# A change to a kernel

A Trainium2 kernel in Tile for eight cores. Each change is traced through the code before it is run; then its result is given, and at the end why.

## The inputs

From the reference program:

~~~python
kernel_name = 'mk_seq_preln_d1_jaxref_r4_11a00e'
~~~

The reference program's inputs, by name, type and shape, before any split over the cores:

~~~text
L0_attn_x: bfloat16 [2, 2048, 1024]
L0_attn_Wq_d: bfloat16 [1024, 12]
L0_attn_bq_d: bfloat16 [12]
L0_attn_W_qk: bfloat16 [12, 128]
L0_attn_b_qk: bfloat16 [128]
L0_attn_Wkv_d: bfloat16 [1024, 4]
L0_attn_bkv_d: bfloat16 [4]
L0_attn_Wv_u: bfloat16 [4, 1024]
L0_attn_bv_u: bfloat16 [1024]
L0_attn_Wo: bfloat16 [1024, 1024]
L0_attn_bo: bfloat16 [1024]
L0_ffn_lora_A: bfloat16 [8, 16, 1024]
L0_ffn_lora_B: bfloat16 [8, 1024, 16]
L0_ffn_W: bfloat16 [1024, 1024]
L0_ffn_bias: bfloat16 [1024]
L0_ffn_lora_weights: bfloat16 [8]
~~~

## The kernel

This version passes the check below. Lines that stand in the diff are not repeated here, as marked.

~~~python
from contextlib import ExitStack
import numpy as np
import ml_dtypes
import concourse.bass as bass
from concourse import mybir
F32 = mybir.dt.float32
BF = mybir.dt.bfloat16
I16 = mybir.dt.int16
I32 = mybir.dt.int32
AF = mybir.ActivationFunctionType
OP = mybir.AluOpType
AX = mybir.AxisListType
ALPHA, GAMMA, FIT = 0.50390625, 0.25, 0.7535041
SAFE_SCORE = 70.0
ALL = [list(range(8))]
CORES = ("core_a", "core_b", "hbm")
bf = ml_dtypes.bfloat16
def input_shard_spec():
    return {
        "L0_attn_x": ("core_a", ("core_b", "hbm"), None),
        "L0_ffn_W": (None, CORES),
        "L0_ffn_lora_A": (None, None, CORES),
    }
def _constants():
    shift = round(-128.0 * np.log2(FIT) * 4) / 4
    c1 = np.zeros((128, 300), np.float32)
    c1[:, 0:128] = np.eye(128)
    selk = c1[0:5, 128:256]
    for j in range(4):
        for l in range(4):
            selk[1 + l, 32 * j + l] = 0.5 if j < 3 else 64.0
        selk[0, 32 * j + 4] = 1.0 if j < 3 else 184.0
    selk[0, 96 + 5] = 16256.0
    selk[0, 96 + 6] = 0.6640625
    selk[0, 96 + 7] = shift
    for l in range(4):
        c1[l, 256 + l] = 2.0
    c1[4, 260:288] = 1.0
    c1 = c1.astype(bf)
    f = np.zeros((128, 5), np.float32)
    f[:, 0] = 1.0
    f[96:100, 0] = 1.0 / np.log(2.0)
# ... lines 43 to 60 stand in the diff
        ps = es.enter_context(tc.tile_pool(name="ps", bufs=1, space=bass.MemoryType.PSUM))
        es.enter_context(tc.manual_schedule())
        def bank(tag, dt=F32, n=1, bufs=1):
            w = 512 * n * (1 if dt == F32 else 2)
            return ps.tile([128, w], dt, tag=tag, bufs=bufs, name="ps" + tag)
        def psA(dt=F32):
            return bank("A", dt, 2, 2)
        def psD(dt=F32):
            return bank("D", dt, 1, 2)
        def psV(dt=F32):
            return bank("V", dt)
        def psE(dt=F32):
            return bank("E", dt)
        ACT.preload_act_table_set("natural_log_exp_and_others")
        bsel = nc.tensor.partition_id() // 4
        x_sb = [cp.tile([128, 1024], BF, name=f"x{t}") for t in range(4)]
        c1 = cp.tile([128, 300], BF, name="c1")
        ident = c1[:, 0:128]
        selk = c1[0:5, 128:256]
# ... lines 80 to 212 stand in the diff
        with tc.collective(replica_groups=ALL, shared_outs=[knall[:]], sems=1) as cc:
# ... lines 214 to 280 stand in the diff
        weff = cp.tile([128, 8, 1024], BF, name="weff")
        wcomb = cp.tile([128, 1024], BF, name="wcomb")
        brow = cp.tile([1, 1024], BF, name="brow")
        hold = {}
        def w_bt():
            coef = cp.tile([128, 1], F32, name="coef")
            POOL.tensor_scalar(coef[:], coefb[:], 2.0, None, OP.mult)
            POOL.tensor_scalar(a_s[:], a_sb[:], coef[:], None, OP.mult)
            p = psE(BF)
            for c in range(8):
                PE.transpose(p[:, c * 128 : (c + 1) * 128], b2[:, c, :, :].rearrange("p n r -> p (n r)"), ident)
            DVE.tensor_copy(bt[:].rearrange("k (p c) -> k c p", c=8), p[:].rearrange("k (c p) -> k c p", c=8))
        def w_eff(h):
            p = psE()
            for q in range(4):
                PE.matmul(p[:, q * 128 : (q + 1) * 128], w_sb[:, h * 4 + q, :], ident, start=(q == 0), stop=False,
                          skip_group_check=True)
            PE.matmul(p[:], a_s[:], bt[:, h * 512 : (h + 1) * 512], start=False, stop=True, skip_group_check=True)
            DVE.tensor_copy(wsh[:, h * 512 : (h + 1) * 512], p[:])
        def w_gather():
            with tc.collective(replica_groups=ALL, shared_outs=[weff[:]], sems=1) as cc:
                (recv,) = cc.sems
                cc.remote_dma_broadcast_einops(weff[:], wsh[:], remote_sem=recv, repeat="R p f -> S p R f")
                cc.wait_inc(recv, 16, acquire=[weff[:]])
        def w_vb():
            p = psE(BF)
            for c in range(8):
                PE.transpose(p[:, c * 4 : c * 4 + 4], wv_sb[:, c * 128 : (c + 1) * 128], ident[0:4, 0:4])
            wvt = cp.tile([128, 8, 4], BF, name="wvt")
            DVE.tensor_copy(wvt[:], p[:, 0:32].rearrange("p (c l) -> p c l", c=8))
            for a in range(2):
                w4 = wvb[:, 528 * a : 528 * a + 640].rearrange("p (j s) -> p j s", s=160)
                for h in range(4):
                    POOL.tensor_scalar(w4[:, :, h * 4 : h * 4 + 4], wvt[:, a * 4 : a * 4 + 4, :], maskb[:, h : h + 1],
                                       None, OP.mult)
        def w_comb(h, q):
            if q == 0:
                hold["p"] = psE()
            p = hold["p"]
            for c in range(q * 2, q * 2 + 2):
                PE.matmul(p[:], wvb[:, c * 128 : (c + 1) * 128], wo_sb[:, c, h * 512 : (h + 1) * 512],
                          start=(c == 0), stop=(c == 7))
            if q == 3:
                DVE.tensor_copy(wcomb[:, h * 512 : (h + 1) * 512], p[:])
        def w_brow(h, q):
            if q == 0:
                hold["p"] = psE()
            p = hold["p"]
            for c in range(q * 2, q * 2 + 2):
                PE.matmul(p[0:1, :], bv_sb[:, c : c + 1], wo_sb[:, c, h * 512 : (h + 1) * 512],
                          start=(c == 0), stop=(c == 7))
# ... lines 332 to 404 stand in the diff
        cur = {}
        def scores(m):
            tt, s = m // 24, m % 24
            A = psA()
            units = [((2 * s + u) // 3, (2 * s + u) % 3) for u in range(2)]
            for u, (kc, j) in enumerate(units):
                PE.matmul(A[:, u * 512 : (u + 1) * 512], kf[32 * j : 32 * j + 32, kc * 128 : (kc + 1) * 128],
                          qf[32 * j : 32 * j + 32, tt, :], start=True, stop=True)
            for kc in range(16):
                if dstep(tt, kc) == s:
                    D = psD()
                    PE.matmul(D[:], kf[96:128, kc * 128 : (kc + 1) * 128], qf[96:128, tt, :], start=True, stop=True)
                    if kc % 2 == 0:
                        cur["u"] = wk.tile([128, 2, 512], I16, name="u", tag="u", bufs=3)
                    DVE.tensor_scalar(cur["u"][:, kc % 2, :], D[:], 0.0, None, OP.max)
                    if kc % 2 == 1:
                        expd(tt, kc // 2)
            P = wk.tile([128, 1024], BF, name="P", tag="P", bufs=13)
            ACT.activation(P[:], A[:], AF.Exp)
            Ps[m] = (P, units)
        def dstep(tt, kc):
            return kc * 3 // 2 if tt < T - 1 else kc * 5 // 4
        def expd(tt, q):
            u = cur["u"][:].rearrange("p k f -> p (k f)")
            z = wk.tile([128, 1024], I16, name="z", tag="z", bufs=3)
            e = wk.tile([128, 1024], I16, name="e", tag="e", bufs=6)
            d = wk.tile([128, 1024], BF, name="d", tag="d", bufs=6)
            DVE.tensor_scalar(z[:], u, 127, 0x3F80, OP.bitwise_and, OP.bitwise_or)
            DVE.tensor_scalar(e[:], u, -128, None, OP.bitwise_and)
            POOL.tensor_tensor(d[:], u.bitcast(BF), z[:].bitcast(BF), OP.mult)
            Ds[tt, q] = (e, d)
        def av(m):
            tt, s = m // 24, m % 24
            if s == 0:
                V[tt] = psV()
            v = V[tt]
            q = s // 3
            e, d = Ds[tt, q]
# ... lines 443 to 458 stand in the diff
            DVE.transpose(vt[:].rearrange("p c l -> p (c l)"), V[tt][:])
            DVE.reciprocal(rec[:], vt[:, :, 4])
            DVE.tensor_tensor(ctx[:].rearrange("p t h l -> p h t l"),
# ... lines 462 to 474 stand in the diff
                if f:
                    f()
                    busy = True
            done = 0
            while queue and (queue[0][1] <= m or m >= N) and done < (1 if busy else 2):
                k, _ = queue.pop(0)
                av(k)
# ... lines 482 to 494 stand in the diff
        for f in bg:
            if f:
                f()
~~~

## The check

Each version is built for the chip and then run in the instruction-level simulator with its race detector on. The run must end, and the outputs must be finite and agree with the reference within bounds. A version can fail by a data race, a semaphore race, a deadlock, NaN or inf, wrong values, a read of memory that it has not written, or a refusal by the build. The simulator fills memory that was never written with NaN and refuses most reads of bytes that still belong to an earlier tile. Tile gives a tile its slot at its first write; tiles of one tag take their slots in the order in which the code first writes them, while other ready work may be reordered; a deadlock over slots is found when the kernel is built.

## Change 1, to the kernel above

~~~diff
--- before.py
+++ after.py
@@ -43,18 +43,21 @@
     for h in range(4):
         f[32 * h : 32 * h + 32, 1 + h] = 1.0
     c1[:, 288:298] = f.view(np.uint16).view(bf)
-    wqc = np.zeros((13, 8, 4, 32), np.float32)
-    wqc[12, :, :, 5] = 1.0
-    wqc[12, :, :, 7] = 1.0
-    return c1, wqc.reshape(13, 1024).astype(bf)
+    wqc = np.zeros((128, 8, 4, 32), np.float32)
+    for g in range(1, 4):
+        wqc[32 * g + 12, :, :, 5] = 1.0
+        wqc[32 * g + 12, :, :, 7] = 1.0
+    pair = np.tile(np.eye(64, dtype=np.float32) / 1024, (2, 2))
+    return c1, wqc.reshape(128, 1024).astype(bf), pair
 def kernel(tc, ins, outs):
     nc = tc.nc
     PE, ACT, DVE, POOL = nc.tensor, nc.scalar, nc.vector, nc.gpsimd
-    c1_np, wqc_np = _constants()
+    c1_np, wqc_np, pair_np = _constants()
     c_1 = nc.inline_tensor(c1_np, name="c_1")
     c_wq = nc.inline_tensor(wqc_np, name="c_wq")
+    c_pair = nc.inline_tensor(pair_np, name="c_pair")
     x_d = ins["L0_attn_x"].rearrange("a s d -> (a s) d")
-    out_d = outs[0].rearrange("b s d -> (b s) d").rearrange("(c t p) f -> t p c f", c=8, t=4, p=128)
+    out_d = outs[0].rearrange("b s d -> (b s) d").rearrange("(c t p) (h f) -> t h p c f", c=8, t=8, p=64, h=2)
     with ExitStack() as es:
         cp = es.enter_context(tc.tile_pool(name="const", bufs=1))
         wk = es.enter_context(tc.tile_pool(name="work", bufs=2))
@@ -80,133 +83,119 @@
         selv = c1[0:32, 256:288]
         qsc = c1[:, 288:290].bitcast(F32)
         maskb = c1[:, 290:298].bitcast(F32)
-        wd = cp.tile([128, 8, 17], BF, name="wd")
+        wd = cp.tile([128, 8, 18], BF, name="wd")
         bd = cp.tile([128, 17], BF, name="bd")
-        wqk = cp.tile([13, 128], BF, name="wqk")
-        wq = cp.tile([13, 8, 4, 32], BF, name="wq")
+        wqk = cp.tile([128, 128], BF, name="wqk")
+        wq = cp.tile([128, 8, 4, 32], BF, name="wq")
+        POOL.memset(wd[:, :, 12:13], 0.0)
+        POOL.memset(wd[:, :, 17:18], 1.0 / 1024)
+        POOL.memset(bd[:, 12:13], 1.0)
+        POOL.memset(wqk[:], 0.0)
         nc.sync.dma_start(out=x_sb[0][:], in_=x_d[0:128, :])
         ACT.dma_start(out=c1[:], in_=c_1[:, :])
+        ACT.dma_start(out=wd[:, :, 0:12], in_=ins["L0_attn_Wq_d"].rearrange("(p c) n -> p c n", p=128))
+        ACT.dma_start(out=wd[:, :, 13:17], in_=ins["L0_attn_Wkv_d"].rearrange("(p c) n -> p c n", p=128))
         nc.sync.dma_start(out=x_sb[1][:], in_=x_d[128:256, :])
-        ACT.dma_start(out=wd[:, :, 0:12], in_=ins["L0_attn_Wq_d"].rearrange("(c p) n -> p c n", p=128))
         nc.sync.dma_start(out=x_sb[2][:], in_=x_d[256:384, :])
-        ACT.dma_start(out=wd[:, :, 12:16], in_=ins["L0_attn_Wkv_d"].rearrange("(c p) n -> p c n", p=128))
         nc.sync.dma_start(out=x_sb[3][:], in_=x_d[384:512, :])
         nc.sync.dma_start(out=bd[:, 0:12], in_=ins["L0_attn_bq_d"][None, :].broadcast_to([128, 12]))
         nc.sync.dma_start(out=bd[:, 13:17], in_=ins["L0_attn_bkv_d"][None, :].broadcast_to([128, 4]))
+        wqk_g = wqk[32:128, :].rearrange("(g k) n -> g k n", k=32)
+        nc.sync.dma_start(out=wqk_g[:, 0:12, :], in_=ins["L0_attn_W_qk"][None, :, :].broadcast_to([3, 12, 128]))
+        nc.sync.dma_start(out=wqk_g[:, 12, :], in_=ins["L0_attn_b_qk"][None, :].broadcast_to([3, 128]))
         nc.sync.dma_start(out=wq[:].rearrange("k h j r -> k (h j r)"), in_=c_wq[:, :])
-        nc.sync.dma_start(out=wqk[0:12, :], in_=ins["L0_attn_W_qk"][:, :])
-        nc.sync.dma_start(out=wqk[12:13, :], in_=ins["L0_attn_b_qk"][None, :])
-        w_sb = cp.tile([128, 8, 128], BF, name="w_sb")
-        nc.sync.dma_start(out=w_sb[:], in_=ins["L0_ffn_W"].rearrange("(c p) d -> p c d", p=128))
-        a_sb = cp.tile([128, 128], BF, name="a_sb")
-        nc.sync.dma_start(out=a_sb[:], in_=ins["L0_ffn_lora_A"].rearrange("n r d -> (n r) d"))
-        coefb = cp.tile([128, 1], BF, name="coefb")
-        nc.sync.dma_start(out=coefb[:], in_=ins["L0_ffn_lora_weights"][:, None].broadcast_to([8, 16]))
-        b_sb = cp.tile([128, 8, 128], BF, name="b_sb")
-        nc.sync.dma_start(out=b_sb[:], in_=ins["L0_ffn_lora_B"].rearrange("n (p c) r -> p n (c r)", p=128))
-        wo_sb = wk.tile([128, 8, 1024], BF, name="wo_sb", tag="ev")
-        nc.sync.dma_start(out=wo_sb[:], in_=ins["L0_attn_Wo"].rearrange("(c p) d -> p c d", p=128))
-        wv_sb = cp.tile([4, 1024], BF, name="wv_sb")
-        nc.sync.dma_start(out=wv_sb[:], in_=ins["L0_attn_Wv_u"][:, :])
-        bv_sb = cp.tile([128, 8], BF, name="bv_sb")
-        nc.sync.dma_start(out=bv_sb[:], in_=ins["L0_attn_bv_u"].rearrange("(c p) -> p c", p=128))
-        bo_sb = cp.tile([1, 1024], BF, name="bo_sb")
-        nc.sync.dma_start(out=bo_sb[:], in_=ins["L0_attn_bo"][None, :])
-        fb = cp.tile([128, 1024], BF, name="fb")
-        nc.sync.dma_start(out=fb[:], in_=ins["L0_ffn_bias"][None, :].broadcast_to([128, 1024]))
         eps = cp.tile([128, 1], F32, name="eps")
         POOL.memset(eps[:], 1e-5)
         onesd = cp.tile([128, 128], BF, name="onesd")
         POOL.memset(onesd[:], 1.0 / 1024)
-        POOL.memset(wd[:, :, 16:17], 1.0 / 1024)
+        wdc = cp.tile([128, 8, 18], BF, name="wdc")
+        POOL.memset(wdc[:, :, 17:18], 1.0 / 1024)
+        cb = cp.tile([128, 4, 128], BF, name="cb")
+        POOL.memset(cb[:], 0.0)
         ones = cp.tile([128, 128], BF, name="ones")
         POOL.memset(ones[:], 1.0)
-        cb = cp.tile([128, 4, 17], BF, name="cb")
-        POOL.memset(cb[:, :, 12:13], 1.0)
-        wvb = cp.tile([128, 1168], BF, name="wvb")
-        POOL.memset(wvb[:], 0.0)
         ss = cp.tile([128, 4], F32, name="ss")
         junk = cp.tile([128, 1024], BF, name="junk")
-        xT = [wk.tile([128, 8, 128], BF, name="xT", tag=("x1T" if t < 2 else "x1c")) for t in range(4)]
+        xT = [wk.tile([128, 8, 128], BF, name="xT", tag="P", bufs=13) for t in range(4)]
         pm = psE()
-        wdc = cp.tile([128, 8, 17], BF, name="wdc")
         cps = psV()
+        def down(t):
+            for c in range(8):
+                PE.matmul(cps[:, t * 32 : t * 32 + 18], xT[t][:, c, :], wdc[:, c, :], start=(c == 0), stop=(c == 7))
         for t in range(4):
             tr = (psD, psD, psA, psA)[t](BF)
+            xv = x_sb[t][:].rearrange("p (k c) -> p c k", c=8)
             for c in range(8):
-                PE.transpose(tr[:, c * 128 : (c + 1) * 128], x_sb[t][:, c * 128 : (c + 1) * 128], ident)
+                PE.transpose(tr[:, c * 128 : (c + 1) * 128], xv[:, c, :], ident)
             if t == 0:
                 for c in range(8):
-                    PE.matmul(pm[:, 0:17], onesd[:], wd[:, c, :], start=(c == 0), stop=(c == 7))
+                    PE.matmul(pm[:, 0:17], onesd[:], wd[:, c, 0:17], start=(c == 0), stop=(c == 7))
             ACT.activation(junk[:], x_sb[t][:], AF.Square, accum_out=ss[:, t : t + 1])
             DVE.tensor_copy(xT[t][:].rearrange("p c t -> p (c t)"), tr[:, 0:1024])
             if t == 0:
-                DVE.tensor_tensor(wdc[:, :, 0:16], wd[:, :, 0:16],
-                                  pm[:, None, 0:16].broadcast_to([128, 8, 16]), OP.subtract)
-                POOL.tensor_copy(wdc[:, :, 16:17], wd[:, :, 16:17])
+                DVE.tensor_tensor(wdc[:, :, 0:17], wd[:, :, 0:17],
+                                  pm[:, None, 0:17].broadcast_to([128, 8, 17]), OP.subtract)
             if t >= 1:
-                for s in ([0, 1] if t == 1 else [t]):
-                    for c in range(8):
-                        PE.matmul(cps[:, s * 32 : s * 32 + 17], xT[s][:, c, :], wdc[:, c, :],
-                                  start=(c == 0), stop=(c == 7))
+                down(t - 1)
+        down(3)
         for a in range(2):
             POOL.tensor_copy(wq[:, a * 4 : a * 4 + 4, :, 0:4],
                              wqk[:].rearrange("k (a j b l) -> k a b j l", a=2, j=4, b=4)[:, a])
-        wsq = cp.tile([13, 128], BF, name="wsq")
+        wsq = cp.tile([128, 128], BF, name="wsq")
         POOL.tensor_tensor(wsq[:], wqk[:], wqk[:], OP.mult)
         cv = cps[:, 0:128].rearrange("p (t n) -> p t n", t=4)
+        mm = cp.tile([128, 4], F32, name="mm")
         mu = cp.tile([128, 4], F32, name="mu")
-        DVE.tensor_copy(mu[:], cv[:, :, 16])
-        m2 = cp.tile([128, 4], F32, name="m2")
-        DVE.tensor_tensor(m2[:], mu[:], mu[:], OP.mult)
         var = cp.tile([128, 4], F32, name="var")
-        DVE.scalar_tensor_tensor(var[:], ss[:], 1.0 / 1024, m2[:], OP.mult, OP.subtract)
         r1 = cp.tile([128, 4], F32, name="r1")
+        cf = cp.tile([128, 4, 17], F32, name="cf")
+        DVE.tensor_copy(mu[:], cv[:, :, 17])
+        DVE.tensor_tensor(mm[:], mu[:], mu[:], OP.mult)
+        DVE.scalar_tensor_tensor(var[:], ss[:], 1.0 / 1024, mm[:], OP.mult, OP.subtract)
         ACT.activation(r1[:], var[:], AF.Ln, bias=eps[:])
         ACT.activation(r1[:], r1[:], AF.Exp, scale=-0.5)
-        cf = cp.tile([128, 4, 16], F32, name="cf")
-        DVE.tensor_tensor(cf[:], cv[:, :, 0:16], r1[:, :, None].broadcast_to([128, 4, 16]), OP.mult)
-        DVE.tensor_tensor(cb[:, :, 13:17], cf[:, :, 12:16], bd[:, None, 13:17].broadcast_to([128, 4, 4]), OP.add)
-        DVE.tensor_tensor(cb[:, :, 0:12], cf[:, :, 0:12], bd[:, None, 0:12].broadcast_to([128, 4, 12]), OP.add)
-        pk = psD(BF)
-        for t in range(4):
-            PE.transpose(pk[0:5, t * 128 : (t + 1) * 128], cb[:, t, 12:17], ident)
+        DVE.tensor_tensor(cf[:], cv[:, :, 0:17], r1[:, :, None].broadcast_to([128, 4, 17]), OP.mult)
+        DVE.tensor_tensor(cb[:, :, 0:5], cf[:, :, 12:17], bd[:, None, 12:17].broadcast_to([128, 4, 5]), OP.add)
+        DVE.tensor_tensor(cb[:, :, 32:128].rearrange("p t (g n) -> p t g n", g=3)[:, :, :, 0:13],
+                          cf[:, :, None, 0:13].broadcast_to([128, 4, 3, 13]),
+                          bd[:, None, None, 0:13].broadcast_to([128, 4, 3, 13]), OP.add)
         pq = psD(BF)
         for t in range(4):
-            PE.transpose(pq[0:13, t * 128 : (t + 1) * 128], cb[:, t, 0:13], ident)
-        km = cp.tile([5, 512], BF, name="km")
-        DVE.tensor_copy(km[:], pk[0:5, 0:512])
+            PE.transpose(pq[:, t * 128 : (t + 1) * 128], cb[:, t, :], ident)
+        cq = cp.tile([128, 512], BF, name="cq")
+        DVE.tensor_copy(cq[:], pq[:, 0:512])
         kall = cp.tile([5, 8, 512], BF, name="kall")
         with tc.collective(replica_groups=ALL, shared_outs=[kall[:]], sems=1) as cc:
             (recv,) = cc.sems
-            cc.remote_dma_broadcast_einops(kall[:], km[:], remote_sem=recv, repeat="R p f -> S p R f")
+            cc.remote_dma_broadcast_einops(kall[:], cq[0:5, :], remote_sem=recv, repeat="R p f -> S p R f")
             cc.wait_inc(recv, 16, acquire=[kall[:]])
-        cq = cp.tile([13, 512], BF, name="cq")
-        ACT.copy(cq[:], pq[0:13, 0:512])
-        sqc = cp.tile([128, 4, 17], F32, name="sqc")
-        DVE.tensor_tensor(sqc[:], cb[:], cb[:], OP.mult)
+        qf = cp.tile([128, 8, 512], BF, name="qf")
+        def q_mm(dsts):
+            for hb in range(8):
+                for g, (tt, dst) in enumerate(dsts):
+                    r = slice(32 + 32 * g, 45 + 32 * g)
+                    PE.matmul(dst[:, hb * 64 : (hb + 1) * 64], wq[r, hb, :, :].rearrange("k j r -> k (j r)"),
+                              cq[r, tt * 64 : (tt + 1) * 64], start=(hb == 0), stop=(hb == 7), skip_group_check=True)
+        qa, qb = psA(), psA()
+        qd, qd2, qe, qv_ = psD(), psD(), psE(), psV()
+        q_mm([(0, qa[:, 0:512]), (1, qa[:, 512:1024]), (4, qd)])
+        ACT.activation(qf[:, 0:2, :].rearrange("p a f -> p (a f)"), qa[:], AF.Copy, scale=qsc)
+        DVE.tensor_scalar(qf[:, 4, :], qd[:], qsc, None, OP.mult)
+        sqc = cp.tile([128, 4, 45], F32, name="sqc")
         nr = cp.tile([128, 2, 4], F32, name="nr")
-        DVE.tensor_reduce(nr[:, 0, :], sqc[:, :, 0:13], AX.X, OP.add)
-        DVE.tensor_reduce(nr[:, 1, :], sqc[:, :, 13:17], AX.X, OP.add)
         nrm = cp.tile([128, 2], BF, name="nrm")
+        DVE.tensor_tensor(sqc[:], cb[:, :, 0:45], cb[:, :, 0:45], OP.mult)
+        DVE.tensor_reduce(nr[:, 0, :], sqc[:, :, 32:45], AX.X, OP.add)
+        DVE.tensor_reduce(nr[:, 1, :], sqc[:, :, 1:5], AX.X, OP.add)
         DVE.tensor_reduce(nrm[:], nr[:], AX.X, OP.max)
-        pn = psE()
-        PE.matmul(pn[0:1, 0:128], ones[0:13, 0:1], wsq[:], start=True, stop=True)
+        q_mm([(2, qb[:, 0:512]), (3, qb[:, 512:1024]), (5, qd2)])
+        PE.matmul(qe[0:1, 0:128], ones[32:45, 0:1], wsq[32:45, :], start=True, stop=True)
         for s in range(2):
-            PE.matmul(pn[0:1, 128 + s * 128 : 256 + s * 128], nrm[:, s : s + 1], ident, start=True, stop=True)
-        qf = cp.tile([128, 8, 512], BF, name="qf")
-        def q_mm(tt, dst):
-            for hb in range(8):
-                PE.matmul(dst[:, hb * 64 : (hb + 1) * 64], wq[:, hb, :, :].rearrange("k j r -> k (j r)"),
-                          cq[:, tt * 64 : (tt + 1) * 64], start=(hb == 0), stop=(hb == 7), skip_group_check=True)
-        for g in range(2):
-            pa = psA()
-            q_mm(2 * g, pa[:, 0:512])
-            q_mm(2 * g + 1, pa[:, 512:1024])
-            ACT.activation(qf[:, 2 * g : 2 * g + 2, :].rearrange("p a f -> p (a f)"), pa[:], AF.Copy, scale=qsc)
+            PE.matmul(qe[0:1, 128 + s * 128 : 256 + s * 128], nrm[:, s : s + 1], ident, start=True, stop=True)
+        ACT.activation(qf[:, 2:4, :].rearrange("p a f -> p (a f)"), qb[:], AF.Copy, scale=qsc)
         sm = cp.tile([1, 8], F32, name="sm")
         wn = cp.tile([1, 32], F32, name="wn")
-        DVE.tensor_reduce(sm[:, 0:2], pn[0:1, 128:384].rearrange("p (s f) -> p s f", s=2), AX.X, OP.max)
+        DVE.tensor_reduce(sm[:, 0:2], qe[0:1, 128:384].rearrange("p (s f) -> p s f", s=2), AX.X, OP.max)
         kn = cp.tile([1, 2], BF, name="kn")
         DVE.tensor_copy(kn[:], sm[:, 1:2].broadcast_to([1, 2]))
         knall = cp.tile([1, 8, 2], BF, name="knall")
@@ -214,67 +203,86 @@
             (recv2,) = cc.sems
             cc.remote_dma_broadcast_einops(knall[:], kn[:], remote_sem=recv2, repeat="R p f -> S p R f")
             cc.wait_inc(recv2, 16, acquire=[knall[:]])
-        DVE.tensor_reduce(wn[:], pn[0:1, 0:128].rearrange("p (h l) -> p h l", l=4), AX.X, OP.add)
+        DVE.tensor_reduce(wn[:], qe[0:1, 0:128].rearrange("p (h l) -> p h l", l=4), AX.X, OP.add)
         DVE.tensor_reduce(sm[:, 2:3], wn[:], AX.X, OP.max)
         DVE.tensor_tensor(sm[:, 3:4], sm[:, 2:3], sm[:, 0:1], OP.mult)
+        DVE.tensor_scalar(qf[:, 5, :], qd2[:], qsc, None, OP.mult)
         kf = cp.tile([128, 2048], BF, name="kf")
-        for g in range(2):
-            pa = psA()
-            for s in range(2):
-                PE.matmul(pa[:, s * 512 : (s + 1) * 512], selk, kall[:, bass.ds(bsel * 4 + 2 * g + s, 1), :],
-                          start=True, stop=True)
-            if g == 0:
-                ACT.copy(kf[:, 0:1024], pa[:])
+        ka, kb = psA(), psA()
+        for g in range(4):
+            dst = (ka, kb)[g // 2][:, (g % 2) * 512 : (g % 2) * 512 + 512]
+            PE.matmul(dst, selk, kall[:, bass.ds(bsel * 4 + g, 1), :], start=True, stop=True)
+            if g % 2 == 0:
+                ACT.copy(kf[:, g * 512 : (g + 1) * 512], dst)
             else:
-                DVE.tensor_copy(kf[:, 1024:2048], pa[:])
+                DVE.tensor_copy(kf[:, g * 512 : (g + 1) * 512], dst)
+        qe2 = psE()
+        q_mm([(6, qe2), (7, qv_)])
+        DVE.tensor_scalar(qf[:, 6, :], qe2[:], qsc, None, OP.mult)
+        ACT.activation(qf[:, 7, :], qv_[:], AF.Copy, scale=qsc)
         flag = cp.tile([1, 1], I32, name="flag")
         DVE.tensor_reduce(sm[:, 4:5], knall[:].rearrange("p r f -> p (r f)"), AX.X, OP.max)
         DVE.tensor_scalar(flag[:], sm[:, 4:5], sm[:, 3:4], 4.0 * SAFE_SCORE * SAFE_SCORE, OP.mult, OP.is_gt)
-        def q_rest(tt):
-            pd = psD()
-            q_mm(tt, pd)
-            DVE.tensor_scalar(qf[:, tt, :], pd[:], qsc, None, OP.mult)
-        for tt in range(4, 8):
-            q_rest(tt)
+        need = nc.values_load(flag[:], min_val=0, max_val=1)
+        with tc.If(need):
+            qall = qf[:].rearrange("p a f -> p (a f)")
+            with tc.For_i(0, 64) as i:
+                qs = wk.tile([128, 64], BF, name="qs")
+                DVE.tensor_copy(qs[:], qall[:, bass.ds(i * 64, 64)])
+                mx = wk.tile([64, 4, 4], F32, name="mx")
+                for j in range(4):
+                    rows = slice(32 * j, 32 * j + 4)
+                    for g in range(2):
+                        pa = psA()
+                        for s in range(2):
+                            PE.matmul(pa[0:64, s * 512 : (s + 1) * 512], qs[rows, :],
+                                      kf[rows, (2 * g + s) * 512 : (2 * g + s + 1) * 512], start=True, stop=True)
+                        DVE.tensor_reduce(mx[:, j, g : g + 1], pa[0:64, :], AX.X, OP.max)
+                    DVE.tensor_tensor(mx[:, j, 2:3], mx[:, j, 0:1], mx[:, j, 1:2], OP.max)
+                z4 = wk.tile([64, 128], BF, name="z4")
+                DVE.memset(z4[:], 0.0)
+                DVE.tensor_scalar(z4[:, 4:128:32], mx[:, :, 2], -1.0, None, OP.mult)
+                DVE.tensor_scalar(z4[:, 100:101], mx[:, 3, 2:3], -np.log(2.0) / 128, None, OP.mult)
+                DVE.tensor_copy(z4[:, 102:103], z4[:, 100:101])
+                pd = psD()
+                PE.matmul(pd[:, 0:64], z4[:], ident[0:64, 0:64], start=True, stop=True)
+                DVE.tensor_tensor(qall[:, bass.ds(i * 64, 64)], qs[:], pd[:, 0:64], OP.add)
         v_act = cp.tile([128, 16, 32], BF, name="v_act")
         v_al = cp.tile([128, 16, 32], BF, name="v_al")
         v_ga = cp.tile([128, 16, 32], BF, name="v_ga")
-        pv = psE()
-        for c in range(16):
-            PE.matmul(pv[:, c * 32 : (c + 1) * 32], kf[0:32, c * 128 : (c + 1) * 128], selv,
-                      start=(c == 0), stop=(c == 15), skip_group_check=True)
-        DVE.tensor_copy(v_act[:].rearrange("p c l -> p (c l)"), pv[:])
-        DVE.tensor_scalar(v_al[:], v_act[:], ALPHA, None, OP.mult)
-        DVE.tensor_scalar(v_ga[:], v_act[:], GAMMA, None, OP.mult)
-        need = nc.values_load(flag[:], min_val=0, max_val=1)
-        with tc.If(need):
-            qv = qf[:].rearrange("p a (h s) -> p a h s", h=8)
-            for t in range(4):
-                mx = wk.tile([128, 4, 8], F32, name="mx")
-                for j in range(4):
-                    for hb in range(8):
-                        part = wk.tile([128, 2], F32, name="part")
-                        qs = wk.tile([128, 128], BF, name="qs")
-                        rows = slice(32 * j, 32 * j + 4)
-                        DVE.tensor_copy(qs[rows, :].rearrange("p (a s) -> p a s", a=2), qv[rows, 2 * t : 2 * t + 2, hb, :])
-                        for g in range(2):
-                            pa = psA()
-                            for s in range(2):
-                                PE.matmul(pa[:, s * 512 : (s + 1) * 512], qs[rows, :],
-                                          kf[rows, (2 * g + s) * 512 : (2 * g + s + 1) * 512], start=True, stop=True)
-                            DVE.tensor_reduce(part[:, g : g + 1], pa[:], AX.X, OP.max)
-                        DVE.tensor_reduce(mx[:, j, hb : hb + 1], part[:], AX.X, OP.max)
-                z4 = wk.tile([128, 8, 128], BF, name="z4")
-                POOL.memset(z4[:], 0.0)
-                for j in range(4):
-                    DVE.tensor_scalar(z4[:, :, 32 * j + 4], mx[:, j, :], -1.0 if j < 3 else -np.log(2.0) / 128, None,
-                                      OP.mult)
-                DVE.tensor_copy(z4[:, :, 102], z4[:, :, 100])
-                for hb in range(8):
-                    pd = psD()
-                    PE.matmul(pd[:, 0:128], z4[:, hb, :], ident, start=True, stop=True)
-                    DVE.tensor_tensor(qv[:, 2 * t : 2 * t + 2, hb, :], qv[:, 2 * t : 2 * t + 2, hb, :],
-                                      pd[:, 0:128].rearrange("p (a s) -> p a s", a=2), OP.add)
+        def v_feat():
+            pv = psE()
+            for c in range(16):
+                PE.matmul(pv[:, c * 32 : (c + 1) * 32], kf[0:32, c * 128 : (c + 1) * 128], selv,
+                          start=(c == 0), stop=(c == 15), skip_group_check=True)
+            DVE.tensor_copy(v_act[:].rearrange("p c l -> p (c l)"), pv[:])
+            DVE.tensor_scalar(v_al[:], v_act[:], ALPHA, None, OP.mult)
+            DVE.tensor_scalar(v_ga[:], v_act[:], GAMMA, None, OP.mult)
+        w_sb = cp.tile([128, 8, 128], BF, name="w_sb")
+        a_sb = cp.tile([128, 128], BF, name="a_sb")
+        coefb = cp.tile([128, 1], BF, name="coefb")
+        b_sb = cp.tile([128, 8, 128], BF, name="b_sb")
+        wo_sb = cp.tile([128, 8, 1024], BF, name="wo_sb")
+        wv_sb = cp.tile([4, 1024], BF, name="wv_sb")
+        bv_sb = cp.tile([128, 8], BF, name="bv_sb")
+        bo_sb = cp.tile([1, 1024], BF, name="bo_sb")
+        fb = cp.tile([128, 512], BF, name="fb")
+        x2 = cp.tile([128, 8, 512], BF, name="x2")
+        pair = cp.tile([128, 128], F32, name="pair")
+        POOL.tensor_copy(w_sb[0:1, 0, 0:1], knall[0:1, 0, 0:1])
+        nc.sync.dma_start(out=w_sb[:], in_=ins["L0_ffn_W"].rearrange("(c p) d -> p c d", p=128))
+        nc.sync.dma_start(out=a_sb[:], in_=ins["L0_ffn_lora_A"].rearrange("n r d -> (n r) d"))
+        nc.sync.dma_start(out=coefb[:], in_=ins["L0_ffn_lora_weights"][:, None].broadcast_to([8, 16]))
+        nc.sync.dma_start(out=b_sb[:], in_=ins["L0_ffn_lora_B"].rearrange("n (p c) r -> p n (c r)", p=128))
+        nc.sync.dma_start(out=wv_sb[:], in_=ins["L0_attn_Wv_u"][:, :])
+        nc.sync.dma_start(out=wo_sb[:], in_=ins["L0_attn_Wo"].rearrange("(c p) d -> p c d", p=128))
+        nc.sync.dma_start(out=bv_sb[:], in_=ins["L0_attn_bv_u"].rearrange("(c p) -> p c", p=128))
+        nc.sync.dma_start(out=bo_sb[:], in_=ins["L0_attn_bo"][None, :])
+        nc.sync.dma_start(out=pair[:], in_=c_pair[:, :])
+        nc.sync.dma_start(out=fb[:], in_=ins["L0_ffn_bias"].rearrange("(h f) -> h f", h=2)[:, None, :].broadcast_to([2, 64, 512]))
+        x_h = x_d.rearrange("(t p) (h f) -> h p t f", p=64, h=2)
+        for h in range(2):
+            nc.sync.dma_start(out=x2[h * 64 : h * 64 + 64], in_=x_h[h])
         bt = cp.tile([128, 1024], BF, name="bt")
         a_s = cp.tile([128, 128], BF, name="a_s")
         wsh = cp.tile([128, 1024], BF, name="wsh")
@@ -332,73 +340,75 @@
             if q == 3:
                 DVE.tensor_tensor(brow[:, h * 512 : (h + 1) * 512], p[0:1, :], bo_sb[:, h * 512 : (h + 1) * 512], OP.add)
         b2 = cp.tile([128, 8, 8, 16], BF, name="b2")
-        POOL.tensor_copy(b2[:].rearrange("p c n r -> p n c r"), b_sb[:].rearrange("p n (c r) -> p n c r", c=8))
-        bg = [None] * 4 + [w_bt, None, lambda: w_eff(0), lambda: w_eff(1), w_gather, w_vb, None, None]
+        wvb = cp.tile([128, 1168], BF, name="wvb")
+        def w_pre():
+            POOL.memset(wvb[:], 0.0)
+            POOL.tensor_copy(b2[:].rearrange("p c n r -> p n c r"), b_sb[:].rearrange("p n (c r) -> p n c r", c=8))
+        bg = [None, v_feat] + [None] * 8 + [w_pre] + [None] * 3 + [w_bt] + [None] * 3 + [lambda: w_eff(0), None, None]
+        bg += [lambda: w_eff(1), None, None, w_gather, w_vb, None, None, None]
         for f in (w_comb, w_brow):
             for h in range(2):
                 for q in range(4):
                     bg.append(lambda f=f, h=h, q=q: f(h, q))
-        evs = {}
-        ctxTs = {}
-        def epilogue(t, p0, p1):
-            n = p1 - p0
-            r = slice(p0, p1)
-            x1 = wk.tile([128, 1024], BF, name="x1")
-            x1c = wk.tile([128, 1024], BF, name="x1c", tag="x1c")
-            xb = wk.tile([128, 1024], BF, name="xb")
-            ms = wk.tile([128, 2], F32, name="ms")
-            x1T = wk.tile([128, 8, 128], BF, name="x1T", tag="x1T")
-            st = wk.tile([128, 8], F32, name="st")
-            osb = wk.tile([128, 1024], BF, name="osb")
+                bg += [None, None]
+        def epilogue(t, ctxT):
+            x1 = wk.tile([128, 512], BF, name="x1")
+            x1c = wk.tile([128, 512], BF, name="x1c")
+            xb = wk.tile([128, 512], BF, name="xb")
+            x1T = wk.tile([128, 4, 128], BF, name="x1T")
+            st = wk.tile([128, 4], F32, name="st")
+            osb = wk.tile([128, 512], BF, name="osb")
             gj = wk.tile([128, 128], F32, name="gj")
-            ctxT = ctxTs[t]
-            def e3(h):
-                sl = slice(h * 512, (h + 1) * 512)
+            def e3():
                 p = psE()
-                PE.matmul(p[r, :], ctxT[:, r], wcomb[:, sl], start=True, stop=False)
-                PE.matmul(p[r, :], ones[0:1, 0:n], brow[:, sl], start=False, stop=True)
-                DVE.scalar_tensor_tensor(x1[r, sl], p[r, :], 1.0, x_sb[t][r, sl], OP.mult, OP.add,
-                                         accum_out=ms[r, h : h + 1])
-                POOL.tensor_tensor(xb[r, sl], x1[r, sl], fb[r, sl], OP.add)
+                for h in range(2):
+                    PE.matmul(p[h * 64 : h * 64 + 64, :], ctxT[:], wcomb[:, h * 512 : (h + 1) * 512],
+                              start=True, stop=False, skip_group_check=True)
+                for h in range(2):
+                    PE.matmul(p[h * 64 : h * 64 + 64, :], ones[0:1, 0:64], brow[:, h * 512 : (h + 1) * 512],
+                              start=False, stop=True, skip_group_check=True)
+                DVE.scalar_tensor_tensor(x1[:], p[:], 1.0, x2[:, t, :], OP.mult, OP.add, accum_out=st[:, 0:1])
+                POOL.tensor_tensor(xb[:], x1[:], fb[:], OP.add)
             def e4():
-                DVE.tensor_scalar(st[r, 0:1], ms[r, 0:1], ms[r, 1:2], 1.0 / 1024, OP.add, OP.mult)
-                DVE.tensor_scalar(x1c[r, :], x1[r, :], st[r, 0:1], None, OP.subtract)
+                p = psE()
+                PE.matmul(p[:, 0:1], pair[:], st[:, 0:1], start=True, stop=True)
+                DVE.tensor_scalar(x1c[:], x1[:], p[:, 0:1], None, OP.subtract)
             def e4b():
                 p = psE(BF)
-                for c in range(8):
-                    PE.transpose(p[:, c * 128 : c * 128 + n], x1c[r, c * 128 : (c + 1) * 128], ident[r, r])
-                DVE.tensor_copy(x1T[:, :, 0:n], p[:].rearrange("p (c t) -> p c t", c=8)[:, :, 0:n])
+                for c in range(4):
+                    PE.transpose(p[:, c * 128 : (c + 1) * 128], x1c[:, c * 128 : (c + 1) * 128], ident)
+                DVE.tensor_copy(x1T[:].rearrange("p c t -> p (c t)"), p[:, 0:512])
             def e5():
                 p = psE()
-                for c in range(8):
-                    PE.matmul(p[r, 0:n], x1T[:, c, 0:n], x1T[:, c, 0:n], start=(c == 0), stop=(c == 7))
-                DVE.tensor_tensor_reduce(gj[r, 0:n], p[r, 0:n], ident[r, r], 1.0 / 1024, 0.0, OP.mult, OP.add,
-                                         st[r, 3:4])
-                ACT.activation(st[r, 5:6], st[r, 3:4], AF.Ln, bias=eps[r, :])
-                ACT.activation(st[r, 6:7], st[r, 5:6], AF.Exp, scale=-0.5)
-            def e7(h, q):
-                sl = slice(h * 512, (h + 1) * 512)
+                for c in range(4):
+                    PE.matmul(p[:, 0:128], x1T[:, c, :], x1T[:, c, :], start=(c == 0), stop=(c == 3))
+                DVE.tensor_tensor_reduce(gj[:], p[:, 0:128], ident, 1.0, 0.0, OP.mult, OP.add, st[:, 1:2])
+            def e6():
+                p = psE()
+                PE.matmul(p[:, 0:1], pair[:], st[:, 1:2], start=True, stop=True)
+                ACT.activation(st[:, 2:3], p[:, 0:1], AF.Ln, bias=eps[:])
+                ACT.activation(st[:, 3:4], st[:, 2:3], AF.Exp, scale=-0.5)
+            def e7(q):
                 if q == 0:
                     hold["f"] = psE()
                 p = hold["f"]
                 for c in range(q * 2, q * 2 + 2):
-                    PE.matmul(p[r, :], x1T[:, c, 0:n], weff[:, c, sl], start=(c == 0), stop=(c == 7))
+                    for h in range(2):
+                        PE.matmul(p[h * 64 : h * 64 + 64, :], x1T[:, c % 4, (c // 4) * 64 : (c // 4) * 64 + 64],
+                                  weff[:, c, h * 512 : (h + 1) * 512], start=(c == 0), stop=(c == 7),
+                                  skip_group_check=True)
                 if q == 3:
-                    DVE.scalar_tensor_tensor(osb[r, sl], p[r, :], st[r, 6:7], xb[r, sl], OP.mult, OP.add)
+                    DVE.scalar_tensor_tensor(osb[:], p[:], st[:, 3:4], xb[:], OP.mult, OP.add)
             def e8():
-                if p0 == 0:
-                    evs[t] = wk.tile([128, 8, 1024], BF, name="ev", tag="ev")
-                ev = evs[t]
-                with tc.collective(replica_groups=ALL, shared_outs=[ev[r]], sems=1) as cc:
+                ev = wk.tile([128, 8, 512], BF, name="ev", bufs=3)
+                with tc.collective(replica_groups=ALL, shared_outs=[ev[:]], sems=1) as cc:
                     (recv,) = cc.sems
-                    cc.remote_dma_broadcast_einops(ev[r], osb[r, :], remote_sem=recv, repeat="R p f -> S p R f")
-                    cc.wait_inc(recv, 16, acquire=[ev[r]])
-                nc.sync.dma_start(out=out_d[t][r], in_=ev[r])
-            steps = [lambda: e3(0), None, lambda: e3(1), None, e4, None, e4b, None, e5]
-            for h in range(2):
-                for q in range(4):
-                    steps.append(lambda h=h, q=q: e7(h, q))
-            return steps + [None, e8]
+                    cc.remote_dma_broadcast_einops(ev[:], osb[:], remote_sem=recv, repeat="R p f -> S p R f")
+                    cc.wait_inc(recv, 16, acquire=[ev[:]])
+                for h in range(2):
+                    nc.sync.dma_start(out=out_d[t, h], in_=ev[h * 64 : h * 64 + 64])
+            return [None, None, e3, None, e4, None, e4b, None, e5, None, e6] + [
+                lambda q=q: e7(q) for q in range(4)] + [None, e8]
         LAG = 9
         T = 8
         Ps, Ds, V = {}, {}, {}
@@ -443,16 +453,14 @@
             work = []
             for h, x, w in ((0, e, v_al), (0, d, v_ga), (1, e, v_al), (1, d, v_ga)):
                 work.append((3, w[:, 2 * q + h, :], x[:].bitcast(BF)[:, h * 512 : (h + 1) * 512]))
-            dv = (work[0:1], work[1:3], work[3:4])[s % 3]
+            dv = ([], work[0:2], work[2:4])[s % 3]
             P, units = Ps.pop(m)
             mm = dv[0:1] + [(j, v_act[:, kc, :], P[:, u * 512 : (u + 1) * 512]) for u, (kc, j) in enumerate(units)]
             for j, w, x in mm + dv[1:]:
                 PE.matmul(v[32 * j : 32 * j + 32, :], w, x, start=(tt, j) not in cur, stop=False, skip_group_check=True)
                 cur[tt, j] = 1
         def finish(tt):
-            t, half = tt // 2, tt % 2
-            if half == 0:
-                ctxTs[t] = wk.tile([128, 128], BF, name="ctxT")
+            ctxT = wk.tile([128, 64], BF, name="ctxT")
             vt = wk.tile([128, 16, 32], F32, name="vt")
             rec = wk.tile([128, 16], F32, name="rec")
             ctx = wk.tile([128, 2, 8, 4], BF, name="ctx")
@@ -462,13 +470,14 @@
                               vt[:].rearrange("p (h t) l -> p h t l", t=2)[:, :, :, 0:4],
                               rec[:].rearrange("p (h t) -> p h t", t=2)[:, :, :, None].broadcast_to([128, 8, 2, 4]),
                               OP.mult)
-            DVE.transpose(ctxTs[t][:, half * 64 : half * 64 + 64], ctx[:].rearrange("p t h l -> p (t h l)"))
+            DVE.transpose(ctxT[:], ctx[:].rearrange("p t h l -> p (t h l)"))
+            return ctxT
         N = 24 * T
         queue = []
         for m in range(N + 40):
             if m < N:
                 scores(m)
-                queue.append((m, m + LAG + (2 if m % 24 == 0 and m else 0)))
+                queue.append((m, m + LAG + (2 if m % 24 == 0 and m else 0) - max(0, (m - N + 24) // 4)))
             busy = False
             if bg and m >= 1:
                 f = bg.pop(0)
@@ -482,13 +491,7 @@
                 done += 1
                 if k % 24 == 23:
                     tt = k // 24
-                    finish(tt)
-                    if tt == 6:
-                        bg += epilogue(3, 0, 64)
-                    elif tt == 7:
-                        bg += epilogue(3, 64, 128)
-                    elif tt % 2 == 1:
-                        bg += epilogue(tt // 2, 0, 128)
+                    bg += epilogue(tt, finish(tt))
                     break
             if m >= N and not queue:
                 break
~~~

### Trace

1. The hunks in order.
 - Constants: `wqc` becomes 128 rows with ones at 32g+12; `pair` (f32, 128x128) is new; `out_d` becomes `t h p c f`.
 - Load and projection: `wd`/`wdc` have 18 columns; `wqk`, `wq`, `cq`, `wsq` have 128 rows; x is transposed with stride 8; `xT` moves to tag P; `pk`/`km` go; `q_mm` runs up to three row groups into tags A, D, E, V.
 - Key norm and kf: `qe` replaces `pn`; kf leaves by quarter banks; the guard becomes `For_i(0, 64)`; `v_feat` is deferred; weight DMAs move behind a POOL write; `x2` and `pair` are new.
 - Background and epilogue: `w_pre`; 64-token epilogues with halves stacked on partitions; `ev` [128,8,512] with 3 slots.
 - av/finish/loop: a new `dv` split, a `ctxT` per tt, and a lag that shrinks at the end.

2. Contraction order. `xv` is `p (k c) -> p c k`, so xT[k,c,t] = x[t,8k+c]. `wd` loads as `(p c) n -> p c n`, so row p, chunk c is also feature 8p+c. These match. `pm` sums all p and c, so its order is free.

3. Columns. wd 12 is 0, 13:17 is Wkv, 17 is 1/1024. `wdc[:, :, 0:17]` is written by DVE and column 17 by a POOL memset. The mean reads `cv[:, :, 17]`. Column 12 gives 0, and `bd[:, 12:13]` = 1.0 makes the constant row. All 18 columns read in `cps` are written by `down`, called for 0,1,2 in the loop and then 3.

4. cb to cq. `cb[:, :, 0:5]` takes columns 12:17, so cq rows 0:5 are one, then kv, as `km` was. Columns 32+32g+n, n<13, hold the query; the memset covers the rest. Transposes write all 128 partitions of `pq`, so nothing unwritten is copied. Norm slices 32:45 and 1:5 hold 13 and 4 values, as before.

5. Who writes wqk? A memset to zero, then `wqk_g[:, 0:12, :]` with pattern [32 rows,3],[1 row,12],[1,128], and `wqk_g[:, 12, :]` with [32 rows,3],[1,128]. The first has a non-leading dim that steps whole partitions. The Trainium skill (DMA page) states that such an SBUF-side pattern builds and runs, but on silicon the generator takes the partition from dim 0 only and puts later steps inside the same row. Read that way, rows 33..43 stay zero and 11 x 256 B land past wqk's row in partitions 32, 64 and 96. Read flat, each group gets its 12 rows. The printed code does not settle which reading the simulator takes; the skill's statement is a silicon measurement of something that builds. This remains the open risk.

6. PSUM slots. A has 2x2 banks, D 2, V 1, E 1: 8 in all. First writes on D: tr0, tr1, pq, qd, qd2; qd2 waits for the cq copy. On A: tr2, tr3, qa, qb, ka, kb; ACT empties qa and qb before its kf copies, so ka and kb get slots. On E: pm, qe, qe2; the last qe read, `wn`, is traced before qe2. On V: cps, qv_, then V[0]. No cycle.

7. Do row tiles 32, 64, 96 collide? In each trip they write qa's two banks and qd, three different banks; the last call uses E and V. PSUM page: different row tiles must not share a bank at once, and these do not. In `qe`, rows 32:45 are followed by K=128 matmuls, which need row group 1 too, into disjoint columns; a start clears bits and leaves data.

8. kf. ACT reads bank 0 of ka and DVE bank 1, then the same in kb: separate banks.

9. Guard loop. 64 trips x 64 columns = 4096 = 8x512. `mx[:, j, 3]` is never written, but only column 2 is read by z4, and z4 is memset first. `pa[0:64]` is read only where written. Each iteration copies its own slice into `qs` before adding.

10. Deferred weights. `POOL.tensor_copy(w_sb[0:1, 0, 0:1], knall...)` precedes the w_sb DMA, a tracked write-after-write. The sync queue then brings b_sb, wo_sb and the rest, and Tile orders each DMA before its reader. `w_pre` (index 10) writes b2 and wvb before w_bt (14) and w_vb.

11. Epilogue. M=64 outputs at partitions 0 and 64 clear only their own quadrants, so one bank carries both halves. `pair` sums p and p±64 with 1/1024: mean in e4, variance in e6 (gj scale 1.0). In e7, `x1T[:, c % 4, (c // 4) * 64 ...]` is feature chunk c. x2 row h*64+p matches `h p t f`, and `out_d[t, h]` is [64,8,512] against ev's half. `p[:, 0:1]` as a pointer scalar from PSUM is allowed; the PSUM page exempts pointer scalars from its one-input limit.

12. finish(t+2) is at 80+24t, a little sooner for the last tile, against e3(t) near 56+17t or 3 steps past finish(t). Slots free in time.

13. av. s%3=0 takes no D work, 1 takes work[0:2], 2 takes work[2:4]: four per q. Last tile: thresholds s+9-s//4 (2 more at s=0); for q=7, expd is at step 18 and av(21) no earlier than 25. P: at most about 12 live of 13. xT's four slots are freed after `down`.

14. Space. wo_sb adds 16 KiB and x2 8, while ev falls from 32 to 24 and the epilogue tiles halve. The complete total is not formed here.

15. Weighing. Slots, indices, arithmetic and order close. The riskiest access is step 5's `wqk_g[:, 0:12, :]`. No printed line closes it on silicon; under the flat pattern, `k=32` with `0:12` puts each row where `wq[r, ...]` reads it. If it is mis-addressed, wrong values or stray overwrites would follow. With the check run in the simulator, a pass is slightly the likelier forecast.

Verdict before the run: it passes the check (chance of passing: 60 in 100).

### Result

The version read memory that it had not written, or went out of bounds.

~~~text
concourse.bass_interp.WorkerFailure: Worker process crashed during simulation: 1 (exit code 1), 2 (exit code 1), 3 (exit code 1), 4 (exit code 1), 5 (exit code 1), 6 (exit code 1), 7 (exit code 1), 8 (exit code 1)
Worker 1 raised ValueError: wqk_115: access pattern [[4096, 3], [1, 1536]] at element offset 4096, with 2-byte elements, spans bytes [0, 3072) of each partition, counted from the tensor's first byte there, but the tensor's bytes there are [0, 256). On trn2 a run past the end does not wrap into the next partition: it lands on whatever is allocated after the tensor in the same one. Keep the access inside the tensor, or allocate one tensor that covers the whole range
(The other workers' errors are in this exception's `raised`, and on stderr.)
~~~

## Trying a fix

Step 5 found this. `wqk_g[:, 0:12, :]` is the message's pattern: offset 4096 is partition 32, 1536 elements are twelve rows, and 3072 bytes overrun the 256. Each group needs its own DMA over consecutive rows; the `wqk_g[:, 12, :]` write goes the same way.

~~~diff
--- before.py
+++ after.py
@@ -101,7 +101,7 @@
         nc.sync.dma_start(out=bd[:, 0:12], in_=ins["L0_attn_bq_d"][None, :].broadcast_to([128, 12]))
         nc.sync.dma_start(out=bd[:, 13:17], in_=ins["L0_attn_bkv_d"][None, :].broadcast_to([128, 4]))
-        wqk_g = wqk[32:128, :].rearrange("(g k) n -> g k n", k=32)
-        nc.sync.dma_start(out=wqk_g[:, 0:12, :], in_=ins["L0_attn_W_qk"][None, :, :].broadcast_to([3, 12, 128]))
-        nc.sync.dma_start(out=wqk_g[:, 12, :], in_=ins["L0_attn_b_qk"][None, :].broadcast_to([3, 128]))
+        for g in range(1, 4):
+            nc.sync.dma_start(out=wqk[32 * g : 32 * g + 12, :], in_=ins["L0_attn_W_qk"][:, :])
+            nc.sync.dma_start(out=wqk[32 * g + 12 : 32 * g + 13, :], in_=ins["L0_attn_b_qk"][None, :])
         nc.sync.dma_start(out=wq[:].rearrange("k h j r -> k (h j r)"), in_=c_wq[:, :])
         eps = cp.tile([128, 1], F32, name="eps")
~~~

Each DMA now walks consecutive partitions through dim 0 and stays inside the 256-byte row, in the two forms the passing version used at base 0. Rows 32g to 32g+12 are filled and the memset still covers the rest. Two DMAs become six, with no new tile or space. The remaining risk is a fault hidden behind this one, in the guard loop or the stacked epilogue, since the run stopped before them. Chance of passing: 69 in 100.

The patched version passed the check.

The run confirms that the access is cured and that the change's layout passes with `wqk` filled group by group; the patched version was not run on a chip. It gives up only the two DMAs that each covered three groups: six take their place. If the cause's "goes the same way" means the same fault, it is false: `wqk_g[:, 12, :]` stepped partitions in dim 0 and kept to one row. That hunk was not tested alone.

## Why change 1 failed

The deciding rule is in both the message and the Trainium skill: an SBUF operand of a DMA takes its partition from dim 0 alone, and later steps stay in that row. Before the change, `wqk` had 13 rows, filled by two plain DMAs with consecutive partitions in dim 0.

A chip would be harmed: such a DMA runs and writes unrelated bytes, and rows 1 to 11 of each group would keep the memset's zeros (not run).

The trace in hindsight. Step 5 found the access and its rule, but stopped at "The printed code does not settle which reading the simulator takes". Step 15 then let "under the flat pattern" carry a pass. That a flat reading was still open was assumed. The printed check names "wrong values", and by the page's dim-0 rule rows 1 to 11 of each group never arrive, so the forecast should have been a failure. That the page says the pattern builds and runs describes silicon, and was no ground for expecting the checker to let it through. Step 15's "No printed line closes it on silicon" is false: the rule that step 5 cites closes it, against the change.

Step 5 was right to blame only the first of the two DMAs. Its "rows 33..43" is only the first group; 65 to 75 and 97 to 107 fare the same. Step 12's 53 entries and 17 steps recount correctly. The patched version passed, so no second fault lay behind this one in the check.

To carry over. When a DMA's SBUF side is regrouped so that a later dim walks partitions, as in `(g k) n -> g k n` sliced over k, work out the furthest byte that the later dims reach from the start offset inside the row, and compare it with the end of the tensor's row in one partition; anything past that end is out of bounds, whatever the flat indexing suggests. A destination walked through a shape register is exempt.
